# A change to a kernel

A Trainium2 kernel in raw Bass. Each change is traced through the code before it is run; then its result is given, and at the end why.

## The inputs

From the reference program:

~~~python
kernel_name = 'mk_audio_tower_d2_tok_audfeat1024_r4_c1dc9d'
~~~

The reference program's inputs, by name, type and shape:

~~~text
x: float32 [8, 512, 375]
L0_tok_W: float32 [64, 256]
L0_tok_b: float32 [256]
L0_tok_alpha: float32 [1]
L0_attn_W_in: float32 [3072, 256]
L0_attn_b_in: float32 [3072]
L0_attn_W_out: float32 [256, 1024]
L0_attn_b_out: float32 [256]
L0_ffn_gate_w: float32 [16, 256]
L0_ffn_gate_bias: float32 [16]
L0_ffn_w1: float32 [16, 128, 256]
L0_ffn_w2: float32 [16, 256, 128]
L0_ffn_w3: float32 [16, 128, 256]
L0_ffn_ws1: float32 [128, 256]
L0_ffn_ws2: float32 [256, 128]
L0_ffn_ws3: float32 [128, 256]
L1_attn_Wq: float32 [256, 256]
L1_attn_Wk: float32 [256, 256]
L1_attn_Wv: float32 [256, 256]
L1_attn_Wbeta: float32 [256, 16]
L1_attn_b_beta: float32 [16]
L1_attn_Wo: float32 [256, 256]
L1_attn_b_o: float32 [256]
L1_attn_ln_g: float32 [256]
L1_attn_ln_b: float32 [256]
L1_ffn_gate_W: float32 [8, 256]
L1_ffn_w1_e: float32 [8, 256, 1024]
L1_ffn_w3_e: float32 [8, 256, 1024]
L1_ffn_w2_e: float32 [8, 1024, 256]
L1_ffn_w1_s: float32 [8, 256, 128]
L1_ffn_w3_s: float32 [8, 256, 128]
L1_ffn_w2_s: float32 [8, 128, 256]
~~~

## The kernel

This version passes the check below. Parts that the changes do not touch are left out, as marked.

~~~python
import numpy as np
import concourse.bass as bass
from concourse import mybir
from contextlib import ExitStack
F32 = mybir.dt.float32
ALU = mybir.AluOpType
ACT = mybir.ActivationFunctionType
AX = mybir.AxisListType
B, L, N = 8, 512, 375
D, DK = 256, 64
P = 125
TB = N // P
TT = B * TB
LC = L // 128
DC = D // 128
# ... lines 16 to 18 left out
E0, F0 = 16, 128
E1, F1 = 8, 1024
# ... lines 21 to 27 left out
SLOTS0 = (TOPK0 * B * N + E0 * (SR0 - 1)) // SR0
SLOTS = (TOPK1 * B * N + E1 * (SR - 1)) // SR
MOST0, MOST1 = -(-B * N // SR0), -(-B * N // SR)
LAG = 5
RING = 6
TURNS0 = -(-SLOTS0 // RING)
EXPERT_BITS = 4
assert E0 <= 2 ** EXPERT_BITS and EXPERT_BITS * RING <= 24
W0 = 4 * F0 + D
RW = D + 1
FIRST, REST = (0, 1), tuple(range(2, FC1))
NOWHERE = 1 << 24
EPS = 1e-5
SCALE = HD ** -0.5
MASKED = -1e30
BIG = 3e38
PRIMED = dict(tok_free=3, xt_ready=1, turned=1, stage_copied=2, xt_ready5=1, turned5=1, stage_copied5=1,
              pj_read=2, rope_ready=2, masked=2, exped=2, ptT_ready=1, o_normed=1, po_added=2,
              hid0_ready=2, y0_added=2, rowsT0_ready=2, unit0_made=2, unitT0_ready=2, result0_copied=2,
              u_made=2, vs_ready=1, beta_ready=1, scanned=2, scan_out=1, l1_added=1,
              hid1_ready=2, y1_added=2, shid_ready=2, xsT_ready=2, ysb_ready=4)
def wait_apart(eng, sem, value, unused):
    eng.wait_ge(sem, value)
    eng.sem_inc(unused, 1)
class Count:
    def __init__(self, eng, sem):
        self.eng, self.sem, self.n = eng, sem, 0
    def __call__(self, ins):
        ins.then_inc(self.sem, 1)
        self.n += 1
        self.eng.wait_ge(self.sem, self.n)
class Unit:
    def __init__(self, b, hp, par):
        self.b, self.hp, self.par = b, hp, par
        self.u = b * HP + hp
def build(nc, x, dct, tok_w, tok_b, tok_alpha, w_in, b_in, w_out, b_out, sincos, mask, ident_in,
          gate0_w, gate0_b, ffn0_w, l1_w, l1_wk, l1_b_beta, l1_wo, l1_rows, gate1_w, ffn1_w, earlier,
          route_rows0, digits, route_rows, dest_in, empty_row, out):
    ctx = ExitStack()
    with ctx:
        def sb(name, shape):
            return ctx.enter_context(nc.sbuf_tensor(name, shape, F32))
# ... lines 70 to 75 stand in the diff
        ident = sb("ident", [128, 128])
        stage = sb("norm_stage", [P, 2, TB, D])
        stats, mean_var, deviation, inverse = (
            [sb(f"{name}{i}", [P, TB, *dims]) for i in range(2)]
            for name, dims in (("stats", [6]), ("mean_var", [2]), ("std", []), ("inverse_std", [])))
        stats4 = sb("own_stats", [P, TB, 6])
        mean_var4 = sb("own_mean_var", [P, TB, 2])
        deviation4 = sb("own_std", [P, TB])
        inverse4 = sb("own_inverse_std", [P, TB])
        eps = sb("eps", [P, 1])
        alpha = sb("alpha", [P, 1])
        alpha_b = sb("alpha_b", [P, D])
        bout_rows = sb("bout_rows", [P, D])
        l1rows = sb("l1_rows", [P, 3, D])
        one = sb("weight_one", [P, 1])
        gate_k0 = sb("gate_of_choice0", [P, TOPK0, TT])
        pos_k0 = ctx.enter_context(nc.sbuf_tensor("row_of_choice0", [P, TOPK0, TT], mybir.dt.uint32))
        place0 = ctx.enter_context(nc.sbuf_tensor("place0", [SR0, RING], mybir.dt.uint32))
        slot_experts0 = ctx.enter_context(nc.sbuf_tensor("slot_experts0", [1, TURNS0], mybir.dt.int32))
        half_shared = sb("shared_weight", [P, 1])
        gate_k = sb("gate_of_choice", [P, TOPK1, TT])
        pos_k = ctx.enter_context(nc.sbuf_tensor("row_of_choice", [P, TOPK1, TT], mybir.dt.uint32))
        place = ctx.enter_context(nc.sbuf_tensor("place", [128, 2, 2], mybir.dt.uint32))
        slot_expert = ctx.enter_context(nc.sbuf_tensor("slot_expert", [1, SLOTS], mybir.dt.int32))
        dest = ctx.enter_context(nc.sbuf_tensor("dest", [P, TOPK0, TT], mybir.dt.int32))
        xs0_dram = nc.dram_tensor("expert_rows0", [SLOTS0 * SR0, RW], F32, kind="Internal").ap()
        ys0_dram = nc.dram_tensor("expert_results0", [TOPK0 * B * N, D], F32, kind="Internal").ap()
        xs_dram = nc.dram_tensor("expert_rows", [SLOTS * SR, RW], F32, kind="Internal").ap()
        ys_dram = nc.dram_tensor("expert_results", [TOPK1 * B * N, D], F32, kind="Internal").ap()
        g0w = sb("gate0_w", [128, DC, E0])
        g1w = sb("gate1_w", [128, DC, E1])
        g0b = sb("gate0_b", [P, E0])
        small = sb("small", [P, 6, TT * E0])
        AR = 22900
        arena = sb("arena", [128, AR])
        class Arena:
            def __init__(self):
# ... lines 113 to 170 left out
        on = xn_flat[:, HP * UW:HP * UW + 2 * TB * 128].rearrange("p (i t h d) -> p i t h d", i=2, t=TB, h=2)
        a = Arena()
        w0_shared = a.take(128, W0)
        hid = a.take(128, 2, GN)
        sg = a.take(128, 2, GN)
        routed0_at = a.at
        cmpA = a.take(P, TT, E0, E0)
        turn_number = a.take(1, TURNS0)
        digits0 = a.take(P, RING)
        R0 = Router(a, E0, TOPK0, TURNS0 * RING, MOST0, SR0, gate_k0, pos_k0, slot_experts0,
                    (bank[1][0:P, 0:TT * E0], bank[2][0:P, 0:TT * E0]))
        a = Arena()
        a.at = routed0_at
        w0 = a.take(128, E0, W0)
        rows0 = a.take(SR0, RING, RW)
        rowsT0 = a.take(128, 2, DC, SR0)
        silu0 = a.take(SR0, 2, F0)
        unit0 = a.take(SR0, 2, F0)
        unitT0 = a.take(128, 2, SR0)
        result0 = a.take(SR0, RING, D)
        a = Arena()
        l1w = a.take(128, DC, 4, D)
        lraw = a.take(128, DC, 2 * D + H1)
        lwo = a.take(128, DC, D)
        hsum = a.take(128, DC, 2, H1)
        bbeta = a.take(128, DC)
        behind = 2 * 3 * DC * F1
        assert a.at <= behind // 2
        a.at = behind
        back0 = a.take(P, TOPK0, TB, D)
        vsb = a.take(128, 2, N)
        bet = a.take(128, 2, N)
        uu = a.take(128, 2, N)
        ss = a.take(128, 2, N)
        oo = a.take(128, DC, N)
        ztmp = a.take(P, TB, D)
# ... lines 207 to 213 stand in the diff
        fw = a.take(128, 2, 3 * DC * F1)
        fhid = a.take(128, 2, FC1, GN)
        fsg = a.take(128, 2, GN)
        a = Arena()
        a.take(128, 2, 3 * DC * F1)
        shid = a.take(128, 2, FC1, SR)
        ssg = a.take(128, 2, SR)
        xs = a.take(128, 2, 2, RW)
        xsT = a.take(128, 2, DC, SR)
        ysb = a.take(128, 2, 2, D)
        a = Arena()
        back = a.take(P, TOPK1, TT, D)
        oT = sb("heads_T", [128, 2, N])
        S = {}
        def s(name):
            if name not in S:
                S[name] = sem(name)
            return S[name]
        phase_done = s("phase_done")
        block = ctx.enter_context(nc.Block())
        def norm_sem(name, k):
            return s(name) if k < 3 else s(name + "5")
        def in_norm(name, k, n):
            return norm_sem(name, k), (k * B if k < 3 else 0) + n
        def barrier(eng, k):
            eng.drain().then_inc(phase_done, 1)
            eng.wait_ge(phase_done, 5 * k)
        def tile_of(buf, g):
            return buf[:, bass.ds(g, 1), 0:D].rearrange("p o d -> p (o d)")
        def walk_batches(step, eng):
            step(0, None, 0)
            with eng.Fori(0, B // 2 - 1) as bb:
                step(2 * bb + 1, 2 * bb, 1)
                step(2 * bb + 2, 2 * bb + 1, 0)
            step(B - 1, B - 2, 1)
            step(None, B - 1, 0)
        def walk_lagged(step, eng):
            def run(b):
                step(*[b - d if not isinstance(b, int) or 0 <= b - d < B else None for d in range(LAG + 1)])
            for b in range(LAG):
                run(b)
            with eng.Fori(LAG, B) as b:
                run(b)
            for b in range(B, B + LAG):
                run(b)
        def walk_slots0(eng, step):
            def run(m, i):
                near = []
                for d in (2, 1, 0, -1):
                    turn = m + (i + d) // RING
                    n = RING * turn + (i + d) % RING
                    near.append((n, (i + d) % RING, turn) if not isinstance(n, int) or 0 <= n < SLOTS0 else None)
# ... lines 266 to 274 left out
        def walk_units(eng, step):
            def run(b, hp, par):
                near = []
                for d in (2, 1, 0, -1, -2):
                    ub, uh = b, hp + d
                    if isinstance(hp, int):
                        ub, uh = (b - 1, uh + HP) if uh < 0 else (b + 1, uh - HP) if uh >= HP else (b, uh)
                    there = not isinstance(ub, int) or 0 <= ub < B
                    near.append(Unit(ub, uh, (par + d) % 2) if there else None)
# ... lines 284 to 295 left out
            with eng.Fori(1, B - 1) as b:
                batch(b)
            batch(B - 1)
            run(B - 1, HP, 0)
            run(B - 1, HP + 1, 1)
        @block.sync
        def _(sp):
# ... lines 303 to 314 left out
            with sp.Fori(1, B // 2) as bb:
# ... lines 316 to 326 left out
            sp.dma_start(g0w[:, :, :], gate0_w).then_inc(s("load_rows"), 16)
            sp.dma_start(g1w[:, :, :], gate1_w).then_inc(s("load_rows"), 16)
# ... lines 329 to 336 left out
            sp.dma_start(w0_shared, ffn0_w[E0]).then_inc(s("w0_shared"), 16)
            barrier(sp, 3)
            sp.dma_start(w0, ffn0_w[0:E0].rearrange("e p n -> p e n")).then_inc(s("w0_ready"), 16)
# ... lines 340 to 366 left out
            with sp.Fori(1, B) as b:
                wait_apart(sp, s("summed0"), b, s("unused"))
                load_back0(b)
            sp.dma_start(fw[:, 1], ffn1_w[E1]).then_inc(s("w1_shared"), 16)
# ... lines 371 to 374 left out
            def slot_weights(slot, i, first=False):
                e = sp.value_load(slot_expert[0:1, bass.ds(slot, 1)], min_val=0, max_val=E1 - 1)
# ... lines 377 to 398 left out
                    sp.wait_ge(s("place_ready"), slot - 1)
                    slot_rows(slot, i)
                    slot_weights(slot, i)
            sp.wait_ge(s("slot_turned"), SLOTS - 2)
            sp.wait_ge(s("place_ready"), SLOTS - 2)
            slot_rows(SLOTS - 1, 0)
            slot_weights(SLOTS - 1, 0)
            for i in range(2):
                n = (SLOTS + 1 - i) // 2
                for a_ in range(2):
                    sp.wait_ge(s(f"y_sent{i}{a_}"), 16 * n)
            barrier(sp, 8)
            yv = ys_dram.rearrange("(k t p) d -> p k t d", k=TOPK1, p=P)
            for q in range(4):
                for k in range(TOPK1):
                    sp.dma_start(back[:, k, q * 6:(q + 1) * 6, :], yv[:, k, q * 6:(q + 1) * 6, :])\
                        .then_inc(s(f"back{q}"), 16)
            ov = out.rearrange("(t p) d -> p t d", p=P)
            for q in range(4):
                sp.wait_ge(s("summed"), q + 1)
                sp.dma_start(ov[:, q * 6:(q + 1) * 6, :], Hs[:, q * 6:(q + 1) * 6, :]).then_inc(s("stored"), 16)
            sp.wait_ge(s("stored"), 64)
        @block.tensor
        def _(pe):
            def turn_batch(k, b, i):
                pe.wait_ge(*in_norm("stage_ready", k, b + 1))
                pe.wait_ge(*in_norm("xt_ready", k, b + 1))
                for c in range(DC):
                    for t in range(TB):
                        m = pe.transpose(bank[4 + c][:, t * P:(t + 1) * P], stage[:, i, t, c * 128:(c + 1) * 128],
                                         ident[0:P, 0:P])
                m.then_inc(norm_sem("turned", k), 1)
            def turn_normed(k, source=None):
                def step(b, before, i):
                    if b is not None and source:
                        source(b, i)
# ... lines 435 to 446 stand in the diff
                              start=True, stop=True)
            m.then_inc(s("cw_made"), 1)
            pe.wait_ge(s("cw_ready"), 1)
            def transform(b, i):
                pe.wait_ge(s(f"x_ready{i}"), b * 8 + (16 - 8 * i))
                for t in range(TB):
                    pe.wait_ge(s("tok_free"), b * TB + t + 1)
                    for c in range(LC):
                        m = pe.matmul(bank[t][0:P, 0:D], xbuf[:, i, c, t * P:(t + 1) * P], cw[:, c, :],
                                      start=(c == 0), stop=(c == LC - 1))
                    m.then_inc(s("tok_made"), 1)
            turn_normed(0, transform)
            barrier(pe, 1)
            pe.wait_ge(s("load_attn"), 80)
            def project(w, t):
                pe.wait_ge(s("xtb_ready"), w.b * TB + t + 1)
                pe.wait_ge(s("pj_read"), w.u * TB + t + 1)
                for c in range(DC):
                    m = pe.matmul(bank[(w.par + t) % 2][0:P, 0:UW], xtb[:, c, t * P:(t + 1) * P],
                                  win[:, c, bass.ds(w.hp * UW, UW)], start=(c == 0), stop=(c == DC - 1))
                m.then_inc(s("pj_made"), 1)
            def turn_qk(w, before):
                pe.wait_ge(s("rope_ready"), (w.u + 1) * TB + 2)
                if before:
                    pe.wait_ge(s("oT_ready"), before.u + 1)
                for k in range(2):
                    for t in range(TB):
                        m = pe.transpose(bank[2 + k][:, t * P:(t + 1) * P],
                                         rk[:, w.par, t, 2 * k:2 * k + 2, :].rearrange("p a b -> p (a b)"),
                                         ident[0:P, 0:P])
                m.then_inc(s("qk_turned"), 1)
            def scores(w, g):
                h, qt = g // TB, g % TB
                pe.wait_ge(s("qkT_ready"), w.u + 1)
                pe.wait_ge(s("masked"), w.u * 6 + g + 1)
                pe.matmul(bank[4 + g % 2][0:P, 0:(qt + 1) * P], qT[:, w.par, h, qt * P:(qt + 1) * P],
                          kT[:, w.par, 0:(qt + 1) * P], start=True, stop=True).then_inc(s("scored"), 1)
# ... lines 484 to 509 left out
            def project_out(w, ahead, bk, tiles):
# ... lines 511 to 513 left out
                for j, t in enumerate(tiles):
                    m = pe.matmul(bank[bk][0:P, j * D:(j + 1) * D], oT[:, w.par, t * P:(t + 1) * P],
                                  wout[:, bass.ds(w.hp, 1), :].rearrange("p o d -> p (o d)"), start=True, stop=True)
                m.then_inc(s("po_made"), 1)
            def attend(w2, w1, w, l1, l2):
                for g in range(6):
                    if l1:
                        turn_probs(l1, g)
                    if w:
                        scores(w, g)
# ... lines 524 to 528 left out
                        turn_heads(l2)
                    if w1 and g == 3:
                        turn_qk(w1, l2)
                    if l2 and g == 4:
                        project_out(l2, w1, 3, (0, 1))
                    if l2 and g == 5:
                        project_out(l2, w1, 2, (2,))
                if l1:
                    weigh(l1, 5)
            walk_units(pe, attend)
            barrier(pe, 2)
            def feed_forward(k, fc, i, w1_at, w3_at, w2_at, hidden, between=None):
                def group_pair(gg, between=None):
                    for j in range(2):
                        for f in range(fc):
                            n = (2 * gg + j) * fc + f
                            r = f % 2 if fc > 1 else j
                            pe.wait_ge(s(f"hid{k}_ready"), n + 1)
                            for w, bk, name in ((w1_at, 0, "up"), (w3_at, 2, "side")):
                                for c in range(DC):
                                    m = pe.matmul(bank[bk + r][:, 0:GN], w(i, c, f),
                                                  XT[:, c, bass.ds((2 * gg + j) * GN, GN)],
                                                  start=(c == 0), stop=(c == DC - 1))
                                m.then_inc(s(f"{name}{k}_made"), 1)
                        if between and j == 0:
                            between()
                    for j in range(2):
                        group = 2 * gg + j
                        pe.wait_ge(s(f"hid{k}_ready"), (group + 1) * fc + 2)
                        for h in range(GT // 2):
                            pe.wait_ge(s(f"y{k}_added"), 2 * group + h + 1)
                            for t in range(2):
                                for f in range(fc):
                                    m = pe.matmul(bank[4 + h][0:P, t * D:(t + 1) * D],
                                                  hidden(j, f)[:, (2 * h + t) * P:(2 * h + t + 1) * P], w2_at(i, f),
                                                  start=(f == 0), stop=(f == fc - 1))
                            m.then_inc(s(f"y{k}_ready"), 1)
# ... lines 566 to 575 stand in the diff
                for counts, w in zip(R.counts, (R.earlier, R.ones)):
                    m = pe.matmul(counts, w, R.any.rearrange("p t e -> p (t e)"), start=True, stop=True)
                m.then_inc(s("counted"), 1)
            count_chosen(0, R0)
            barrier(pe, 3)
            w0s = w0_shared[:, 0:4 * F0].rearrange("p (w c n) -> p w c n", w=2, c=DC)
            def w0_1(i, c, f):
                return w0s[:, 0, c, :]
            def w0_3(i, c, f):
                return w0s[:, 1, c, :]
            def w0_2(i, f):
                return w0_shared[:, 4 * F0:W0]
            def hid0(j, f):
                return hid[:, j, :]
            pe.wait_ge(s("w0_shared"), 16)
            feed_forward(0, 1, 0, w0_1, w0_3, w0_2, hid0)
            barrier(pe, 4)
            turns_at_hand = {}
            def expert_of(slot, fresh):
                n, i, turn = slot
                if fresh:
                    turns_at_hand[0] = pe.value_load(slot_experts0[0:1, bass.ds(turn, 1)], min_val=0,
                                                     max_val=2 ** (EXPERT_BITS * RING) - 1)
                return (turns_at_hand[0] >> (EXPERT_BITS * i)) & (2 ** EXPERT_BITS - 1)
            def slot0(n2, n1, n0, l1):
                down_expert = up_expert = None
                if l1:
                    down_expert = expert_of(l1, l1[1] == RING - 1 or isinstance(l1[0], int) and l1[0] == SLOTS0 - 1)
                if n1:
                    up_expert = expert_of(n1, n1[1] in (0, 1))
                if n2:
                    n, i, turn = n2
                    pe.wait_ge(s(f"rows0_ready{i}"), 16 * turn + 16)
                    pe.wait_ge(s("rowsT0_ready"), n + 1)
                    for c in range(DC):
                        m = pe.transpose(bank[i % 2][:, c * SR0:(c + 1) * SR0], rows0[:, i, c * 128:(c + 1) * 128],
                                         ident[:, :])
                    m.then_inc(s("rows0_turned"), 1)
                if n1:
                    n, i, turn = n1
                    pe.wait_ge(s("rowsT0_ready"), n + 3)
                    pe.wait_ge(s("unit0_made"), n + 1)
                    for c in range(DC):
                        m = pe.matmul(bank[2 + i % 2][0:SR0, 0:2 * F0].rearrange("p (w n) -> p w n", w=2),
                                      rowsT0[:, i % 2, c, :],
                                      w0[:, bass.ds(up_expert, 1), 0:4 * F0].rearrange("p o (w c n) -> p (o w) c n", w=2, c=DC)
                                      [:, :, c, :], start=(c == 0), stop=(c == DC - 1))
                    m.then_inc(s("up0_slot"), 1)
                if n0:
                    n, i, turn = n0
                    pe.wait_ge(s("unit0_made"), n + 3)
                    pe.wait_ge(s("unitT0_ready"), n + 1)
                    pe.transpose(bank[4 + i % 2][:, 0:SR0], unit0[:, i % 2, :], ident[:, :])\
                        .then_inc(s("unit0_turned"), 1)
                if l1:
                    n, i, turn = l1
                    pe.wait_ge(s("unitT0_ready"), n + 3)
                    pe.wait_ge(s("result0_copied"), n + 1)
                    pe.matmul(bank[6 + i % 2][0:SR0, 0:D], unitT0[:, i % 2, :],
                              w0[:, bass.ds(down_expert, 1), 4 * F0:W0].rearrange("p o n -> p (o n)"), start=True, stop=True)\
                        .then_inc(s("result0_made"), 1)
            pe.wait_ge(s("w0_ready"), 16)
            walk_slots0(pe, slot0)
            barrier(pe, 5)
            def products(b, c, qs):
                for q in qs:
                    pe.wait_ge(s(("u_made", "vs_ready", "beta_ready", "scan_out")[q]), DC * b + c + (2 if q == 0 else 1))
                    for kc in range(DC):
# ... lines 644 to 649 stand in the diff
                        pe.wait_ge(s("l1w_ready"), 1)
                    pe.wait_ge(s("xt_ready"), 2 * B + b2 + 2)
                    products(b2, 0, (0, 1))
                if b3 is not None:
                    pe.wait_ge(s("scan_out"), DC * b3 + DC + 1)
                    pe.wait_ge(s("l1_added"), b3 + 1)
                    for t in range(TB):
                        for c in range(DC):
                            m = pe.matmul(bank[6 + t // 2][0:P, t % 2 * D:(t % 2 + 1) * D], oo[:, c, t * P:(t + 1) * P],
                                          lwo[:, c, :], start=(c == 0), stop=(c == DC - 1))
                    m.then_inc(s("l1_out"), 1)
                if b2 is not None:
                    products(b2, 0, (2, 3))
                if b5 is not None:
                    pe.wait_ge(s("xt_ready"), 2 * B + (B if b1 is None else b1) + 1)
                    turn_batch(3, b5, 1)
                if b2 is not None:
                    products(b2, 1, (0, 1))
                if b1 is not None:
                    if b5 is not None:
                        pe.wait_ge(s("xt_ready5"), b5 + 2)
# ... lines 671 to 680 stand in the diff
            def w1_1(i, c, f):
                return f13[:, i, 0, c, f * 128:(f + 1) * 128]
            def w1_3(i, c, f):
                return f13[:, i, 1, c, f * 128:(f + 1) * 128]
            def w1_2(i, f):
                return f2[:, i, f, :]
            def hid1(j, f):
                return fhid[:, j, f, :]
            pe.wait_ge(s("w1_shared"), 16)
            feed_forward(1, FC1, 1, w1_1, w1_3, w1_2, hid1, lambda: count_chosen(1, R1))
            barrier(pe, 7)
            def turn_rows(slot, i):
                pe.wait_ge(s(f"xs_ready{i}"), slot * 8 + (16 - 8 * i))
                pe.wait_ge(s("xsT_ready"), slot + 1)
                for c in range(DC):
                    for a_ in range(2):
                        m = pe.transpose(bank[2 + i][:, (2 * c + a_) * 128:(2 * c + a_ + 1) * 128],
                                         xs[:, i, a_, c * 128:(c + 1) * 128], ident[:, :])
                m.then_inc(s("slot_turned"), 1)
            def slot_hidden(slot, i, units):
                if units[0] == 0:
                    pe.wait_ge(s(f"w13_ready{i}"), slot * 8 + (16 - 8 * i))
                    pe.wait_ge(s("xsT_ready"), slot + 3)
                for f in units:
                    pe.wait_ge(s("shid_ready"), slot * FC1 + f + 1)
                    for q, w in enumerate((w1_1, w1_3)):
                        for c in range(DC):
                            m = pe.matmul(bank[f % 2][:, q * SR:(q + 1) * SR], w(i, c, f), xsT[:, i, c, :],
                                          start=(c == 0), stop=(c == DC - 1))
                    m.then_inc(s("slot_up"), 1)
            def slot_result(slot, i):
                pe.wait_ge(s(f"w2_ready{i}"), slot * 8 + (16 - 8 * i))
                pe.wait_ge(s("shid_ready"), (slot + 1) * FC1 + 2)
                pe.wait_ge(s("ysb_ready"), 2 * slot + 2)
                for a_ in range(2):
                    for f in range(FC1):
                        m = pe.matmul(bank[4 + 2 * i + a_][:, 0:D], shid[:, i, f, a_ * 128:(a_ + 1) * 128], w1_2(i, f),
# ... lines 718 to 734 left out
        def _(act):
            def deviations(k, b):
                act.wait_ge(*in_norm("var_ready", k, b + 1))
                act.activation(deviation[k // 3][:, :], mean_var[k // 3][:, :, 1], ACT.Sqrt, bias=eps[:, 0:1])\
                    .then_inc(norm_sem("sd_ready", k), 1)
            def copy_batch(k, b):
                act.wait_ge(*in_norm("turned", k, b + 2))
                for c in range(DC):
                    ins = act.activation(XT[:, c, bass.ds(b * N, N)], bank[4 + c][:, 0:N], ACT.Copy)
                ins.then_inc(norm_sem("xt_ready", k), 1)
            def copy_turned(k):
                def step(b, before, i):
                    if b is not None:
                        deviations(k, b)
                    if before is not None:
                        copy_batch(k, before)
                walk_batches(step, act)
            act.wait_ge(s("eps_ready"), 1)
            copy_turned(0)
            barrier(act, 1)
            def exps(w, g):
                h, qt = g // TB, g % TB
                wd, o = (qt + 1) * P, (0, P, 3 * P)[qt]
                act.wait_ge(s("masked"), w.u * 6 + g + 3)
                act.activation(pr[:, w.par, h, o:o + wd], sm[:, g % 2, 0:wd], ACT.Exp, bias=nmax[:, g % 2:g % 2 + 1],
                               scale=-1.0).then_inc(s("exped"), 1)
            def copy_probs(w, g):
                wd = (g % TB + 1) * P
                act.wait_ge(s("p_turned"), w.u * 6 + g + 1)
                act.activation(ptT[:, g % 2, 0:wd], bank[6][0:P, 0:wd], ACT.Copy).then_inc(s("ptT_ready"), 1)
            def attend(w2, w1, w, l1, l2):
                for g in range(6):
                    if l1:
                        copy_probs(l1, g)
                    if g == 0 and l1:
                        exps(l1, 5)
                    if g and w:
                        exps(w, g - 1)
                    if g == 1 and l2:
                        act.wait_ge(s("o_turned"), l2.u + 1)
                        act.activation(oT[:, l2.par, :], bank[2][:, 0:N], ACT.Copy).then_inc(s("oT_ready"), 1)
            walk_units(act, attend)
            barrier(act, 2)
            def silus(k, fc, e, sgv):
                with act.Fori(0, NG // 2) as gg:
                    for j in range(2):
                        for f in range(fc):
                            n = (e * NG + 2 * gg + j) * fc + f
                            r = f % 2 if fc > 1 else j
                            act.wait_ge(s(f"up{k}_made"), n + 1)
                            act.wait_ge(s(f"hid{k}_ready"), n + 1)
# ... lines 786 to 792 stand in the diff
            def slot0(n2, n1, n0, l1):
                if n2:
                    n, i, turn = n2
                    act.wait_ge(s("rows0_turned"), n + 1)
                    act.activation(rowsT0[:, i % 2].rearrange("p c n -> p (c n)"), bank[i % 2][:, 0:D], ACT.Copy)\
                        .then_inc(s("rowsT0_ready"), 1)
                if n1:
                    n, i, turn = n1
                    act.wait_ge(s("up0_slot"), n + 1)
                    act.wait_ge(s("unit0_made"), n + 1)
                    act.activation(silu0[:, i % 2, :], bank[2 + i % 2][0:SR0, 0:F0], ACT.Silu)\
                        .then_inc(s("slot0_silu"), 1)
            walk_slots0(act, slot0)
            barrier(act, 5)
            def decay(b, c):
                act.wait_ge(s("l1_made1"), DC * b + c + 1)
                act.wait_ge(s("u_made"), DC * b + c + 1)
                act.activation(vsb[:, c, :], bank[1][:, 0:N], ACT.Copy).then_inc(s("vs_ready"), 1)
                act.wait_ge(s("l1_made2"), DC * b + c + 1)
                act.wait_ge(s("scanned"), DC * b + c + 1)
                act.activation(bet[:, c, :], bank[2][:, 0:N], ACT.Sigmoid, bias=bbeta[:, c:c + 1])\
                    .then_inc(s("beta_ready"), 1)
            def attend1(b0, b1, b2, b3, b4, b5):
                if b2 is not None:
                    decay(b2, 0)
                if b5 is not None:
                    copy_batch(3, b5)
                if b0 is not None:
                    act.wait_ge(s("back0_ready"), (b0 + 1) * (16 * TOPK0))
                    for k in range(TOPK0):
                        for t in range(TB):
                            ins = act.activation(back0[:, k, t, :], back0[:, k, t, :], ACT.Copy,
                                                 scale=gate_k0[:, k, bass.ds(b0 * TB + t, 1)])
                    ins.then_inc(s("scaled0"), 1)
                if b2 is not None:
                    decay(b2, 1)
                if b1 is not None:
                    copy_batch(2, b1)
                if b3 is not None:
                    act.wait_ge(s("var4_ready"), b3 + 1)
                    act.activation(deviation4[:, :], mean_var4[:, :, 1], ACT.Sqrt, bias=eps[:, 0:1])\
                        .then_inc(s("sd4_ready"), 1)
                if b4 is not None:
                    deviations(3, b4)
                if b0 is not None:
# ... lines 838 to 840 left out
            act.wait_ge(s("gate1_made"), 1)
            act.wait_ge(s("gate1_max"), 1)
            act.activation(small[:, 1, 0:TT * E1], small[:, 0, 0:TT * E1], ACT.Exp).then_inc(s("gate1_exp"), 1)
# ... lines 844 to 873 left out
        def _(pool):
            pool.memset(eps[:, :], EPS).then_inc(s("eps_ready"), 1)
            def keep_batch(k, b, i):
                pool.wait_ge(*in_norm("stage_ready", k, b + 1))
                pool.tensor_copy(XN[:, bass.ds(b * TB, TB), 0:D], stage[:, i]).then_inc(norm_sem("stage_copied", k), 1)
            def keep_normed(k):
                with pool.Fori(0, B // 2) as bb:
# ... lines 881 to 886 left out
            def place_tile(b, t):
                if not isinstance(b, int) or b > 0:
                    pool.wait_ge(s("pj_made"), b * HP * TB - TB + t + 1)
                pool.tensor_copy(xtb[:, :, t * P:(t + 1) * P], XT[:, :, bass.ds(b * N + t * P, P)])\
# ... lines 891 to 901 left out
            def attend(w2, w1, w, l1, l2):
                if w2 and isinstance(w2.hp, int) and w2.hp == 0:
# ... lines 904 to 908 left out
                if w and isinstance(w.hp, int) and w.hp == 0:
# ... lines 910 to 928 left out
            def slot0(n2, n1, n0, l1):
                if l1:
                    n, i, turn = l1
                    if not isinstance(turn, int) or turn > 0:
# ... lines 933 to 936 left out
                    pool.indirect_dma_start(out=ys0_dram,
                                            out_offset=bass.IndirectOffsetOnAxis(ap=place0[:, i:i + 1], axis=0),
                                            in_=result0[:, i, :], in_offset=None, bounds_check=TOPK0 * B * N - 1,
# ... lines 940 to 942 left out
            def attend1(b0, b1, b2, b3, b4, b5):
                if b5 is not None:
                    keep_batch(3, b5, 1)
                if b0 is not None:
                    pool.wait_ge(s("scaled0"), b0 + 1)
                    if not isinstance(b0, int) or b0 > 0:
# ... lines 949 to 953 left out
                if b1 is not None:
                    keep_batch(2, b1, 0)
                if b3 is not None:
                    z = XN[:, bass.ds(b3 * TB, TB), 0:D]
                    wait_apart(pool, s("normed4"), b3 + 1, s("unused"))
                    pool.tensor_tensor(z, z, l1rows[:, 1, :].unsqueeze(1).to_broadcast([P, TB, D]), ALU.mult)\
                        .then_inc(s("scaled4"), 1)
                    wait_apart(pool, s("scaled4"), b3 + 1, s("unused"))
# ... lines 962 to 970 left out
            def send_results(slot, i, first=False):
# ... lines 972 to 978 left out
                for a_ in range(2):
                    pool.wait_ge(s("ysb_ready"), 2 * slot + a_ + 5)
                    pool.sem_inc(s("unused"), 1)
                    pool.indirect_dma_start(out=ys_dram,
                                            out_offset=bass.IndirectOffsetOnAxis(
                                                ap=place[:, i, a_:a_ + 1], axis=0),
                                            in_=ysb[:, i, a_, :], in_offset=None, bounds_check=TOPK1 * B * N - 1,
# ... lines 986 to 994 left out
        def _(v):
# ... lines 996 to 998 left out
            def variances(k, b, src):
# ... lines 1000 to 1002 left out
                wait_apart(v, *in_norm("stats_ready", k, b + 1), s("unused"))
# ... lines 1004 to 1006 left out
            def normalise_batch(k, b, i, src, kept=None):
                v.wait_ge(*in_norm("sd_ready", k, b + 1))
                v.reciprocal(inverse[k // 3][:, :], deviation[k // 3][:, :]).then_inc(norm_sem("inverse_ready", k), 1)
                v.wait_ge(*in_norm("inverse_ready", k, b + 1))
                v.wait_ge(*in_norm("turned", k, b + 1))
                if kept is not None:
# ... lines 1013 to 1017 left out
            def normalise(k, src, kept=None, source=None):
                def step(b, before, i):
                    if before is not None:
                        normalise_batch(k, before, 1 - i, src, kept)
                    if b is not None:
# ... lines 1023 to 1065 left out
            def mask_scores(w, g):
                wd = (g % TB + 1) * P
                v.wait_ge(s("exped"), w.u * 6 + g + 1)
                wait_apart(v, s("scored"), w.u * 6 + g + 1, s("unused"))
# ... lines 1070 to 1080 left out
            def add_out(w, n, bk, t, tiles):
# ... lines 1082 to 1085 left out
                v.tensor_tensor(h, bank[bk][0:P, 0:tiles * D], h, ALU.add).then_inc(s("po_added"), 1)
# ... lines 1087 to 1104 left out
            def top(src, e, out_ap, keep_n, before, T):
# ... lines 1106 to 1116 left out
                if keep_n is not None:
                    chain(v.tensor_scalar(out_ap, out_ap, float(keep_n), None, ALU.is_lt))
            def sm3(k, e):
                return small[:, k, 0:TT * e].rearrange("p (t e) -> p t e", e=e)
            v.wait_ge(s("gate0_sig"), 1)
            sig, sbias = sm3(0, E0), sm3(1, E0)
            chain(v.tensor_tensor(sbias, sig, g0b[:, :].unsqueeze(1).to_broadcast([P, TT, E0]), ALU.add))
            s4 = sbias.rearrange("p t (g e) -> p (t g) e", g=4)
            gm = small[:, 2, 0:TT * 4]
            chain(v.tensor_reduce(gm, s4, AX.X, ALU.max))
            kp = small[:, 3, 0:TT * 4]
# ... lines 1128 to 1130 left out
            off = small[:, 4, 0:TT * 4]
# ... lines 1132 to 1134 left out
            top(sbias, E0, R0.rank, None, cmpA, TT)
# ... lines 1136 to 1255 left out
            def decay_values(b, c, before=None):
# ... lines 1257 to 1265 left out
                if before is not None:
                    v.wait_ge(s("l1_out"), before + 1)
                v.tensor_tensor(oo[:, c, :], bank[3][:, 0:N], ss[:, c, :], ALU.mult).then_inc(s("scan_out"), 1)
            def attend1(b0, b1, b2, b3, b4, b5):
                if b5 is not None:
                    normalise_batch(3, b5, 1, Hs, kept=1)
                if b1 is not None:
                    normalise_batch(2, b1, 0, Hs, kept=B + 2)
                if b2 is not None:
                    decay_values(b2, 0, b3)
                if b3 is not None:
                    z = XN[:, bass.ds(b3 * TB, TB), 0:D]
                    v.wait_ge(s("l1_out"), b3 + 1)
                    v.wait_ge(s("stage_copied"), B + b3 + 3)
                    v.tensor_tensor(ztmp[:, 0:2, :], bank[6][0:P, :].rearrange("p (t d) -> p t d", t=2),
                                    l1rows[:, 0, :].unsqueeze(1).to_broadcast([P, 2, D]), ALU.add)
                    v.tensor_tensor(ztmp[:, 2, :], bank[7][0:P, 0:D], l1rows[:, 0, :], ALU.add)\
                        .then_inc(s("l1_added"), 1)
                    v.wait_ge(s("l1_added"), b3 + 2)
                    v.tensor_tensor(z, z, ztmp[:, :, :], ALU.add).then_inc(s("z_made"), 1)
                    wait_apart(v, s("z_made"), b3 + 1, s("unused"))
                    for t in range(TB):
                        ins = v.bn_stats(stats4[:, t, :], tile(XN, b3 * TB + t))
                    ins.then_inc(s("stats4_ready"), 1)
                    wait_apart(v, s("stats4_ready"), b3 + 1, s("unused"))
                    for t in range(TB):
                        ins = v.bn_aggr(mean_var4[:, t, :], stats4[:, t, :])
                    ins.then_inc(s("var4_ready"), 1)
                if b2 is not None:
                    decay_values(b2, 1)
                if b4 is not None:
                    h = Hs[:, bass.ds(b4 * TB, TB), :]
                    v.wait_ge(s("offset4"), b4 + 1)
                    v.tensor_tensor(h, h, XN[:, bass.ds(b4 * TB, TB), 0:D], ALU.add).then_inc(s("h_added"), 1)
                    wait_apart(v, s("h_added"), b4 + 1, s("unused"))
                    variances(3, b4, Hs)
                if b0 is not None:
                    combine(b0)
                    variances(2, b0, Hs)
                    if isinstance(b0, int) and b0 == 0:
                        prepare_weights()
                if b3 is not None:
                    v.wait_ge(s("sd4_ready"), b3 + 1)
                    v.reciprocal(inverse4[:, :], deviation4[:, :]).then_inc(s("inverse4_ready"), 1)
                    v.wait_ge(s("inverse4_ready"), b3 + 1)
                    for t in range(TB):
                        g = b3 * TB + t
                        ins = v.tensor_scalar(tile(XN, g), tile(XN, g), mean_var4[:, t, 0:1], inverse4[:, t:t + 1],
                                              ALU.subtract, ALU.mult)
                    ins.then_inc(s("normed4"), 1)
# ... lines 1316 to 1322 stand in the diff
                v.wait_ge(s("gate1_made"), 1)
                chain(v.tensor_reduce(reduced, scores, AX.X, ALU.max))
                v.tensor_tensor(below, scores, reduced.unsqueeze(2).to_broadcast([P, TT, E1]), ALU.subtract)\
                    .then_inc(s("gate1_max"), 1)
            def softmax():
                v.wait_ge(s("gate1_exp"), 1)
                chain(v.tensor_reduce(reduced, probs, AX.X, ALU.add))
                chain(v.reciprocal(reduced, reduced))
                chain(v.tensor_tensor(probs, probs, reduced.unsqueeze(2).to_broadcast([P, TT, E1]), ALU.mult))
            def rank_experts():
                top(probs, E1, R1.rank, None, compare1, TT)
            choose, find_rows, find_experts = route(1, R1, probs)
            def find_all():
                find_rows()
                find_experts()
                chain(v.tensor_scalar(gate_k[:, :, :], gate_k[:, :, :], 0.5, None, ALU.mult))
                v.sem_inc(s("routed"), 1)
            def hid1(j, f):
                return fhid[:, j, f, :]
            experts(1, FC1, fsg, hid1, lambda g: half_shared[:, 0:1],
                    {(0, 0): below_maximum, (0, 1): softmax, (0, 3): rank_experts, (0, 5): choose, (1, 1): find_all})
            barrier(v, 7)
            def slot_units(slot, i):
                for f in range(FC1):
                    v.wait_ge(s("slot_silu"), slot * FC1 + f + 1)
                    v.tensor_tensor(shid[:, i, f, :], bank[f % 2][:, SR:2 * SR], ssg[:, f % 2, :], ALU.mult)\
                        .then_inc(s("shid_ready"), 1)
            with v.Fori(0, (SLOTS - 1) // 2) as ss_:
                slot_units(2 * ss_, 0)
                slot_units(2 * ss_ + 1, 1)
            slot_units(SLOTS - 1, 0)
            barrier(v, 8)
            for q in range(4):
                v.wait_ge(s(f"back{q}"), 32)
                for k in range(TOPK1):
                    for t in range(6 * q, 6 * q + 6):
                        ins = v.scalar_tensor_tensor(Hs[:, t, :], back[:, k, t, :], gate_k[:, k, t:t + 1], Hs[:, t, :],
# ... lines 1360 to 1362 left out
def kernel(x, L0_tok_W, L0_tok_b, L0_tok_alpha, L0_attn_W_in, L0_attn_b_in, L0_attn_W_out, L0_attn_b_out,
# ... lines 1364 to 1384 left out
    earlier = (np.arange(P)[:, None] < np.arange(P)[None, :]).astype(np.float32)
    route_rows0, route_rows1 = (
        np.concatenate([np.tile(np.arange(TT) > 0, e), np.arange(most) * rows, np.arange(slots), np.ones(e),
                        np.arange(choices)]).astype(np.float32)
        for e, most, rows, slots, choices in ((E0, MOST0, SR0, TURNS0 * RING, TOPK0), (E1, MOST1, SR, SLOTS, TOPK1)))
    digits = (2.0 ** (EXPERT_BITS * np.arange(RING))).astype(np.float32)
    dest = np.arange(TOPK0 * B * N, dtype=np.int32).reshape(TOPK0, TT, P).transpose(2, 0, 1)
# ... lines 1392 to 1419 left out
    out = nc.dram_tensor("result_dram", [B * N, D], F32, kind="ExternalOutput").ap()
    build(nc, *args, out)
    r = run_bass_kernel_spmd(nc, [arrays], core_ids=[0])
    return r.results[0]["result_dram"].reshape(B, N, D)
~~~

## The check

Each version is built for the chip and then run in the instruction-level simulator with its race detector on. The run must end, and the outputs must be finite and agree with the reference within bounds. A version can fail by a data race, a semaphore race, a deadlock, NaN or inf, wrong values, a read of memory that it has not written, or a refusal by the build. The simulator fills memory that was never written with NaN and refuses most reads of bytes that still belong to an earlier tile. The race detector takes semaphore waits and drains, with what follows from them, as order. Queue order serves between TensorE's matmuls and transposes, except in the row-tile case below; on another engine it does not order a compute instruction's write after an earlier compute instruction's read, whatever the distance. It also counts as data races, when nothing orders them, two engines on one PSUM bank and 32-partition quadrant, reads included; two matmuls from different row tiles of one tiling mode into one bank and quadrant; and two Pool instructions in which different Q7 cores both read or both write the same 16 partitions, the cores being counted from each operand's start partition. A wait on an engine's compute instruction covers its earlier compute instructions. Most reads of SBUF or PSUM bytes last written under another tensor's name are refused, padding included.

## Change 1, to the kernel above

~~~diff
--- before.py
+++ after.py
@@ -70,6 +70,8 @@
         def sem(name):
             return ctx.enter_context(nc.semaphore(name))
         bank = [ctx.enter_context(nc.psum_tensor(f"bank{i}", [128, 512], F32)) for i in range(8)]
+        scores0 = bank[0][0:P, 0:TT * E0]
+        scores1 = bank[7][0:P, D:D + TT * E1]
         Hs = sb("hidden", [P, TT, D])
         XN = sb("normed", [P, TT, RW])
         XT = sb("normed_T", [128, DC, B * N])
@@ -207,7 +209,7 @@
         sum0 = a.take(P, TB, D)
         a = Arena()
         R1 = Router(a, E1, TOPK1, SLOTS, MOST1, SR, gate_k, pos_k, slot_expert,
-                    (bank[7][0:P, 0:TT * E1], bank[7][0:P, TT * E1:2 * TT * E1]))
+                    (bank[6][0:P, 0:TT * E1], bank[6][0:P, TT * E1:2 * TT * E1]))
         compare1 = a.take(P, TT, E1, E1)
         assert a.at <= 3 * DC * F1
         a = Arena()
@@ -435,12 +437,13 @@
                     if before is not None:
                         turn_batch(k, before, 1 - i)
                 walk_batches(step, pe)
-            def gate_scores(w, e, bk, sem_name):
-                for t in range(TT):
+            def gate_scores(k, b, w, scores, e):
+                pe.wait_ge(*in_norm("xt_ready", k, b + 2))
+                for t in range(b * TB, (b + 1) * TB):
                     for c in range(DC):
-                        m = pe.matmul(bank[bk][0:P, t * e:(t + 1) * e], XT[:, c, t * P:(t + 1) * P], w[:, c, :],
+                        m = pe.matmul(scores[:, t * e:(t + 1) * e], XT[:, c, t * P:(t + 1) * P], w[:, c, :],
                                       start=(c == 0), stop=(c == DC - 1))
-                m.then_inc(s(sem_name), 1)
+                return m
             pe.wait_ge(s("load_tok"), 80)
             for c in range(LC):
                 m = pe.matmul(bank[c // 2][:, (c % 2) * D:(c % 2 + 1) * D], cT[:, c * 128:(c + 1) * 128], tokw,
@@ -566,10 +569,12 @@
                 group_pair(0, between)
                 with pe.Fori(1, NG // 2) as gg:
                     group_pair(gg)
-            turn_normed(1)
-            pe.wait_ge(s("xt_ready"), 2 * B + 1)
             pe.wait_ge(s("load_rows"), 96)
-            gate_scores(g0w, E0, 0, "gate0_made")
+            for b in range(B):
+                turn_batch(1, b, b % 2)
+                if b:
+                    gate_scores(1, b - 1, g0w, scores0, E0)
+            gate_scores(1, B - 1, g0w, scores0, E0).then_inc(s("gate0_made"), 1)
             def count_chosen(k, R):
                 pe.wait_ge(s(f"load_route{k}"), 48 if k == 0 else 32)
                 pe.wait_ge(s("chosen"), k + 1)
@@ -644,6 +649,7 @@
                         m = pe.matmul(bank[q][:, 0:N], l1w[:, kc, q, c * 128:(c + 1) * 128],
                                       XT[:, kc, bass.ds(b * N, N)], start=(kc == 0), stop=(kc == DC - 1))
                     m.then_inc(s(f"l1_made{q}"), 1)
+            scored = []
             def attend1(b0, b1, b2, b3, b4, b5):
                 if b2 is not None:
                     if isinstance(b2, int) and b2 == 0:
@@ -671,10 +677,17 @@
                     turn_batch(2, b1, 0)
                 if b2 is not None:
                     products(b2, 1, (2, 3))
+                if isinstance(b5, int):
+                    if b3 is not None:
+                        pe.wait_ge(s("l1_added"), b3 + 2)
+                    for b in range(len(scored), min(len(scored) + 2, b5)):
+                        gate_scores(3, b, g1w, scores1, E1)
+                        scored.append(b)
             walk_lagged(attend1, pe)
-            pe.wait_ge(s("xt_ready5"), B + 1)
+            for b in range(len(scored), B):
+                m = gate_scores(3, b, g1w, scores1, E1)
+            m.then_inc(s("gate1_made"), 1)
             barrier(pe, 6)
-            gate_scores(g1w, E1, 6, "gate1_made")
             fwv = fw.rearrange("p i (w n) -> p i w n", w=3)
             f13 = fwv[:, :, 0:2, :].rearrange("p i w (c n) -> p i w c n", c=DC)
             f2 = fwv[:, :, 2, :].rearrange("p i (f n) -> p i f n", f=FC1)
@@ -786,7 +799,7 @@
                             act.activation(sgv[:, r, :], bank[r][:, 0:GN], ACT.Silu).then_inc(s(f"silu{k}"), 1)
             copy_turned(1)
             act.wait_ge(s("gate0_made"), 1)
-            act.activation(small[:, 0, :], bank[0][0:P, 0:TT * E0], ACT.Sigmoid).then_inc(s("gate0_sig"), 1)
+            act.activation(small[:, 0, :], scores0, ACT.Sigmoid).then_inc(s("gate0_sig"), 1)
             barrier(act, 3)
             silus(0, 1, 0, sg)
             barrier(act, 4)
@@ -1316,7 +1329,7 @@
             walk_lagged(attend1, v)
             barrier(v, 6)
             v.memset(half_shared[:, :], 0.5 / E1)
-            scores = bank[6][0:P, 0:TT * E1].rearrange("p (t e) -> p t e", e=E1)
+            scores = scores1.rearrange("p (t e) -> p t e", e=E1)
             reduced = small[:, 2, 0:TT]
             below, probs = sm3(0, E1), sm3(1, E1)
             def below_maximum():
~~~

### Trace

1. Hunks in order.
 - Allocation: `scores0` names bank 0, partitions 0:125, columns 0:384; `scores1` names bank 7, columns 256:448.
 - Router R1: its two count regions move from bank 7 to bank 6, columns 0:192 and 192:384.
 - `gate_scores`: now takes one batch, waits `xt_ready` or `xt_ready5` at b+2, writes three tiles and returns the last matmul.
 - PE after barrier 2: `turn_normed(1)` becomes a Python loop of `turn_batch(1, b, b % 2)` interleaved with `gate_scores`; the `load_rows` 96 wait moves ahead of it, and the 2B+1 wait goes.
 - `scored = []` is added before `attend1`.
 - `attend1` tail: a wait on `l1_added` and up to two batches of gate 1. After the walk, the remaining batches run and `gate1_made` is raised; the old gate call after barrier 6 goes.
 - ACT: Sigmoid reads `scores0`.
 - Vector: `scores` views `scores1`.

2. Shapes. TT is 24, so TT·E0 = 384 and TT·E1 = 192. 384 fp32 columns is 1536 bytes; 256+192 = 448 columns ends at 1792 of 2048 bytes. Each gate matmul writes [125, 16] or [125, 8] into a single bank, from `XT[:, c, t*P:(t+1)*P]` (128×125) and `w[:, c, :]` (128×e). These are the former operands, fp32 into PSUM, and legal.

3. Does the rewritten turn loop keep the stage slot? The old walk calls `step(1, 0, 1)`, giving `turn_batch(k, 0, 0)`, then `step(2, 1, 0)`, giving `turn_batch(k, 1, 1)`, and last `step(None, 7, 0)`, giving `turn_batch(k, 7, 1)`. The slot is always b % 2, as in the new call.

4. Is XT written before gate 0 reads it? `xt_ready` is primed at 1 and gains 8 in norm 0, so it stands at 9. ACT's copy of batch b in norm 1 brings it to b+10. `gate_scores(1, b, ...)` waits 8+b+2 = b+10. For b=0 that is 10, for b=3 13, for b=7 17, which equals the removed 2B+1. The interleaved call for b-1 waits b+9, already met by `turn_batch`'s own wait of 8+b+1. No new cycle arises, and ACT's other copies write other column ranges of XT.

5. The moved `load_rows` wait: could SP be held by the turning that PE now delays? SP prints the two gate loads with no wait beside them, and they precede `barrier(sp, 3)`. The other four DMAs lie in left-out lines. The printed lines show no dependency of SP on norm 1's `turned`. The value 96 also covers g1w for the later gate.

6. Bank 0 while norm 1 runs. The transposes of `turn_batch` use banks 4 and 5. The projection traffic in banks 0 and 1 ended before `barrier(pe, 2)`. The Sigmoid waits `gate0_made`, attached to batch 7's last matmul, and matmuls complete in program order, so all 24 tiles are in place. Feed-forward reuses bank 0 only after barrier 3, which ACT joins after its Sigmoid and with a drain. R0's counts sit in banks 1 and 2.

7. Accumulation flags. Each tile is a closed group, c=0 with start and c=1 with stop, back to back on PE. The Trainium skill's PSUM page says that `first_mm` clears bits over the bank × quadrants and not data, so finished scores stay when a later group starts in the same bank. In bank 7 the l1 output for t=2 takes columns 0:256, disjoint from 256:448. Its groups are also closed, each pair of c being adjacent, so neither side clears bits in the middle of the other's sum.

8. Trips of `walk_lagged`. For b = 0..4, b5 is None. In `Fori(5, 8)` b5 is an expression, so `isinstance(b5, int)` fails. Then:
 - b=8: b5=3, b3=5; range(0, min(2,3)) gives batches 0, 1.
 - b=9: b5=4, b3=6; batches 2, 3.
 - b=10: b5=5, b3=7; range(4, 5) gives 4.
 - b=11: b5=6, b3=None; batch 5.
 - b=12: b5=7; batch 6.
 After the walk, range(7, 8) gives batch 7 and defines `m`. Every batch is scored exactly once.

9. Suspicion: PE writes bank 7 while Vector reads its columns 0:256, a collision in bank × quadrant. Vector's read is `v.tensor_tensor(ztmp[:, 2, :], bank[7][0:P, 0:D], ...)` with `.then_inc(s("l1_added"), 1)`. Primed at 1, `l1_added` reaches b3+2 once batch b3's read has finished. PE waits b3+2: 7, 8, 9 at b=8, 9, 10. In the other direction, Vector's next read waits `l1_out`, raised by a later PE matmul and so covering the gate matmuls ahead of it. At b=11, 12 and the tail, b3 is absent and the last read (b3=7) was covered by the wait for 9. No access is left unordered.

10. Can that wait deadlock? At b=8 Vector reaches `l1_added` after `normalise_batch(3, 3)`, `normalise_batch(2, 7)` and `decay_values(6, 0, 5)`. Those need `turned` counts of earlier batches, the products of (6, 0) and `l1_out` for 5, all issued by PE earlier in this step or before. `stage_copied` at B+b3+3 corresponds to Pool keeping batch 5 in norm 2, from an earlier step. Nothing printed on that path waits for PE's next step.

11. `xt_ready5` for gate 1: primed at 1, it is b+2 after ACT's copy of batch b. The newest batch at b=9 is 3, needing 5; ACT copies it in step 8 after PE's `turn_batch(3, 3)`. At b=12 batch 6 needs 8, copied in step 11. The tail needs 9, the same value as the removed `B + 1` wait. Copies of norm 2 write XT batch 7 last, at step 8, long before batch 7 is scored. The steps agree with the lag.

12. After barrier 6: Vector waits `gate1_made` 1 and reads bank 7 in `below_maximum`, then PE's counts go to bank 6. Bank 6's previous reader is Vector's `ztmp[:, 0:2, :]` add, before barrier 6. Feed-forward uses banks 0 to 3 and `bank[4 + h]`; GN columns must fit 512, so GT is at most 4 and h stops at 1, clear of 6 and 7. The slot results use 4..7 only after barrier 7. Scores and counts keep separate banks, merely exchanged.

13. New names: `scores0` and `scores1` are closed over by the PE, ACT and Vector bodies. The list `scored` does not affect `s("scored")`, which is a string key. `gate_scores` is defined before both uses, and its returned instruction accepts `then_inc`.

14. Weighing: the riskiest new access is gate 1 writing bank 7 beside the l1 output, and `pe.wait_ge(s("l1_added"), b3 + 2)` closes it. The other open point is the unprinted part of SP's `load_rows`, with no visible cycle. The forecast is that the version passes.

Verdict before the run: it passes the check (chance of passing: 90 in 100).

### Result

The version passed the check.

## Why change 1 passed

A near version failed with a data race:

~~~text
PsumBankConflict: PSUM bank conflict (core 0): PE WRITE(bank7) and the earlier DVE READ(bank7) both use PSUM bank 7, partitions 0-31, and nothing orders them: the earlier instruction is DVE instruction #3035 and engine PE is only synchronized with DVE instructions through #3033.
Prior Instruction I-11405 : DVE TensorTensor out=[dt.float32@arena_set+19622:[[22900, 125], [1, 256]]] in=[dt.float32@bank7_set:[[512, 125], [1, 256]], dt.float32@l1_rows_set:[[768, 125], [1, 256]]] op=AluOpType.add  update:S[l1_added]++1
[cut]
~~~

From that version to this one:

~~~diff
--- before.py
+++ after.py
@@ -679,4 +679,6 @@
                     products(b2, 1, (2, 3))
                 if isinstance(b5, int):
+                    if b3 is not None:
+                        pe.wait_ge(s("l1_added"), b3 + 2)
                     for b in range(len(scored), min(len(scored) + 2, b5)):
                         gate_scores(3, b, g1w, scores1, E1)
~~~

The easiest place to break is bank 7. Gate 1's scores occupy columns 256:448, while PE's l1 output for t=2 occupies columns 0:256 and Vector reads it into `ztmp[:, 2, :]`. Disjoint columns do not help: the check's text and the skill's PSUM page both count conflicts by bank and 32-partition quadrant.

The near version lacks only `if b3 is not None: pe.wait_ge(s("l1_added"), b3 + 2)`. Its message names a PE write of bank7 against DVE #3035, the TensorTensor that reads bank7 and `l1_rows` and raises `l1_added`; PE was ordered only through #3033. Likely #3033 is the `scan_out` multiply of `decay_values(b2, 0, b3)`, which PE's `products(b2, 1, (2, 3))` already waits for, and likely the pair is at b=8, where gate 1 starts; the message prints no step.

With the wait, `l1_added` (primed 1) must reach 7, 8 and 9 at b=8, 9 and 10, which is the completed read for b3=5, 6 and 7. At b=11 and 12, and after the walk, no l1 read remains. In the other direction, Vector's next bank 7 read waits `l1_out`, raised by a later PE matmul. On a chip the skill page describes such an overlap as a `PSUM_COLLISION` error that can give wrong data (not run).

The trace in hindsight. The forecast was right. Step 9 decided it: it raised the bank 7 collision as a question and closed it with the very wait that the near version lacks, and its values 7, 8, 9 recount correctly. Step 8's schedule also recounts: batches 0, 1; 2, 3; 4; 5; 6; then 7.

Step 1 is false in "waits `xt_ready` or `xt_ready5` at b+2": for k=1, `in_norm` adds 8, so the value is b+10; step 4 has it right.

Step 5 rested partly on left-out SP lines, and the passing run settles in the simulator that moving the `load_rows` wait does not deadlock. It settles the same for the added `l1_added` wait of step 10.

To carry over. When PE work is moved beside another engine's reads of the same PSUM bank, check that a PE wait covers the last such read, even for disjoint columns. A wait on that engine's slightly earlier instruction does not cover it.
